# A change to a kernel

A Trainium2 kernel in raw Bass. Each change is traced through the code before it is run; then its result is given, and at the end why.

## The inputs

From the reference program:

~~~python
kernel_name = 'mk_adaln_d1_jaxref_r8_0240f4'
_drawn_inputs = setup_inputs
def setup_inputs(seed: int=0):
    np.random.seed(seed)
    _w = jnp.asarray
    def _L0_attn_setup():
        import jax, jax.numpy as jnp
        import numpy as np
        N_LAYER = 12
        N_HEAD = 16
        N_EMBD = 128
        key = jax.random.key(seed)
        k0, k1, k2 = jax.random.split(key, 3)
        B, T, C = (4, 256, N_EMBD)
        inputs_embeds = jax.random.normal(k0, (B, T, C), dtype=jnp.float32)
        Wqkv = jax.random.normal(k1, (N_LAYER, 3 * C, C), dtype=jnp.float32) * 0.0002
        bqkv = jnp.zeros((N_LAYER, 3 * C), dtype=jnp.float32)
        Wproj = jax.random.normal(k2, (N_LAYER, C, C), dtype=jnp.float32) * 0.0002
        bproj = jnp.zeros((N_LAYER, C), dtype=jnp.float32)
        return {'inputs_embeds': inputs_embeds, 'Wqkv': Wqkv, 'bqkv': bqkv, 'Wproj': Wproj, 'bproj': bproj}
    _L0_attn_in = _L0_attn_setup()
    def _L0_ffn_setup():
        import jax, jax.numpy as jnp
        import numpy as np
        TOP_K = 2
        EPS = 1e-09
        key = jax.random.key(seed)
        ks = jax.random.split(key, 6)
        B, T, D, H, E = (4, 256, 128, 256, 8)
        x = jax.random.normal(ks[0], (B, T, D), dtype=jnp.float32)
        Wg = jax.random.normal(ks[1], (E, D), dtype=jnp.float32) * 0.02
        W1 = jax.random.normal(ks[2], (E, 2 * H, D), dtype=jnp.float32) * 0.02
        b1 = jax.random.normal(ks[3], (E, 2 * H), dtype=jnp.float32) * 0.02
        Wo = jax.random.normal(ks[4], (D, H), dtype=jnp.float32) * 0.02
        bo = jax.random.normal(ks[5], (D,), dtype=jnp.float32) * 0.02
        return {'x': x, 'Wg': Wg, 'W1': W1, 'b1': b1, 'Wo': Wo, 'bo': bo}
    _L0_ffn_in = _L0_ffn_setup()
    _L0_c = _w((lambda *s: np.random.randn(*s).astype(np.float32) * 0.05)(8, 128))
    _L0_wmod = _w((lambda *s: np.random.randn(*s).astype(np.float32) * 0.05)(128, 6 * 128) * 128 ** (-0.5))
    _d = {'L0_attn_inputs_embeds': _L0_attn_in['inputs_embeds'], 'L0_attn_Wqkv': _L0_attn_in['Wqkv'], 'L0_attn_bqkv': _L0_attn_in['bqkv'], 'L0_attn_Wproj': _L0_attn_in['Wproj'], 'L0_attn_bproj': _L0_attn_in['bproj'], 'L0_ffn_Wg': _L0_ffn_in['Wg'], 'L0_ffn_W1': _L0_ffn_in['W1'], 'L0_ffn_b1': _L0_ffn_in['b1'], 'L0_ffn_Wo': _L0_ffn_in['Wo'], 'L0_ffn_bo': _L0_ffn_in['bo'], 'L0_c': _L0_c, 'L0_wmod': _L0_wmod}
    _x0 = _d['L0_attn_inputs_embeds']
    _d['L0_attn_inputs_embeds'] = jax.random.normal(jax.random.fold_in(jax.random.key(seed), 1), (8, 256, 128), dtype=_x0.dtype)
    del _x0
    return _d
def setup_inputs(seed=0):
    import zlib
    import numpy as np
    out = dict(_drawn_inputs(seed))
    spreads = {'L0_attn_bqkv': (0.0, 0.8), 'L0_attn_bproj': (0.0, 0.1)}
    factors = {'L0_attn_Wqkv': 8.0,
     'L0_attn_Wproj': 8.0,
     'L0_ffn_Wg': 8.0,
     'L0_ffn_W1': 8.0,
     'L0_ffn_b1': 23.559,
     'L0_ffn_Wo': 8.0,
     'L0_ffn_bo': 26.937}
    for name, (base, spread) in spreads.items():
        noise = np.random.default_rng([zlib.crc32(name.encode()), seed]).standard_normal(out[name].shape)
        drawn = base * np.exp(spread * noise) if base else spread * noise
        out[name] = jnp.asarray(drawn.astype(out[name].dtype))
    for name, factor in factors.items():
        out[name] = (out[name] * factor).astype(out[name].dtype)
    return out
~~~

## The kernel

This version passes the check below. Parts that the changes do not touch are left out, as marked.

~~~python
from contextlib import ExitStack
import numpy as np
import concourse.bass as bass
from concourse import mybir
P = 128
ALU = mybir.AluOpType
ACT = mybir.ActivationFunctionType
AX = mybir.AxisListType
F32 = mybir.dt.float32
F32R = mybir.dt.float32r
LN_EPS = 1e-5
TOPK_EPS = 1e-9
N_HEAD = 16
MIN_GATE = 0.25
def adaln_attention_moe(nc, x, w_layer, b_kv, wg_t, w1_t, b1_t, wo_t, bo_row, c_t, wmod, consts, sel, out):
    NTOK, C = x.shape
    L = w_layer.shape[0]
    E = wg_t.shape[1]
    H1 = w1_t.shape[2]
    HID = H1 // 2
    NJ = HID // P
    B = c_t.shape[1]
    NT = NTOK // P
    TPB = NT // B
    NP = B // 2
    TPP = 2 * TPB
    CH = TPP * P
    assert C == P and CH == 512 and NJ == 2 and L % 2 == 0 and L > 2
    with ExitStack() as ctx:
        def sb(name, shape, dt=F32):
            return ctx.enter_context(nc.sbuf_tensor(name, shape, dt))
        def sem(name):
            return ctx.enter_context(nc.semaphore(name))
        def f32(ap):
            return ap.bitcast(F32)
        bank = ctx.enter_context(nc.psum_tensor("bank", [P, NP, 512], F32))
        half = ctx.enter_context(nc.psum_tensor("half", [P, NP, 512], F32))
        spread_banks, out_bank, back_bank = half[:, 0:2], half[:, 2, :], half[:, 3, :]
        last_out, last_back = (half[:, 2, :], half[:, 0, :]), (half[:, 3, :], half[:, 1, :])
        FRONT, REAR = range(0, NP // 2), range(NP // 2, NP)
        const_sb = sb("const_sb", [P, 3 * P + E])
        ident, center, head_mask = (const_sb[:, i * P:(i + 1) * P] for i in range(3))
# ... lines 43 to 46 left out
        x_sb = sb("x_sb", [P, NT, P])
# ... lines 48 to 53 left out
        b1_sb = sb("b1_sb", [P, E, H1 // P])
# ... lines 55 to 68 left out
        sign2, negated, size2 = sb("sign2", [P, 2, B]), sb("negated", [P, 2, B]), sb("size2", [P, 2, B])
        gates = sb("gates", [P, 2, B])
# ... lines 71 to 80 left out
        t_first = sb("t_first", [P, B, P])
        t_whole = t_first[:].rearrange("p (q b) c -> p q (b c)", b=2)
        t_hi = sb("t_hi", [P, NP, 2 * P], F32R)
        t_lo = sb("t_lo", [P, NP, 2 * P], F32R)
        kv = sb("kv", [P, NP, 2, 2 * P])
        q_t = sb("q_t", [P, NP, 2 * P])
        gv = sb("gv", [P, NP, 2 * P])
# ... lines 88 to 94 stand in the diff
        h_hi = sb("h_hi", [P, NTOK], F32R)
        h_lo = sb("h_lo", [P, NTOK], F32R)
        score = sb("score", [P, NT, E])
        work = sb("work", [P, 5, NT, E])
        small = sb("small", [P, 8, NT])
        comb = sb("comb", [P, NT, 2 * E])
# ... lines 101 to 110 stand in the diff
        names = """w_in bkv_in w_ready out_ready out_stored consts_built rstd_done mean_rstd_done shift_done
            w_split w1_round w1_ready mv_done eps_done small_in sel_ready w1_in t_ready gm_ready wo_done
# ... lines 113 to 119 stand in the diff
        block = ctx.enter_context(nc.Block())
        def count(layer, p):
            return layer * NP + (p + 1)
        def first_chunk(n):
            return isinstance(n, int) and n == 0
        def chunk(n, size):
            return slice(n * size, (n + 1) * size) if isinstance(n, int) else bass.ds(n * size, size)
        x_in = [sem(f"x_in{p}") for p in range(NP)]
        @block.sync
        def _(sp):
            def load_x(p):
                sp.dma_start(x_sb[:, p * TPP:(p + 1) * TPP, :],
                             x[p * CH:(p + 1) * CH].rearrange("(t p) c -> p t c", p=P)).then_inc(x_in[p], 16)
# ... lines 133 to 161 left out
            for b in range(2):
                sp.wait_ge(S["out_ready"], NP + b)
                tiles = slice((NP - 1) * TPP + b * TPB, (NP - 1) * TPP + (b + 1) * TPB)
# ... lines 165 to 168 left out
        def _(pool):
# ... lines 170 to 172 left out
            def make_rstd(p, mv_sem, eps_sem, rstd_sem):
                tiles = slice(p * TPP, (p + 1) * TPP)
                pool.wait_ge(S[mv_sem], (p + 1) * TPP)
                nc.gpsimd.tensor_scalar(var_eps[:, tiles], mean_var[:, tiles, 1], LN_EPS, None,
                                        ALU.add).then_inc(S[eps_sem], 1)
                pool.wait_ge(S[eps_sem], p + 1)
                nc.gpsimd.tensor_tensor(rstd[:, tiles], var_eps[:, tiles], neg_half[:, 0:TPP],
                                        ALU.pow).then_inc(S[rstd_sem], 1)
            def make_shift(p):
                tiles = slice(p * TPP, (p + 1) * TPP)
# ... lines 183 to 223 left out
            for layer in range(E + 2, L):
                pool.wait_ge(S["t_ready"], layer * NP)
                prepare(layer, layer % 2)
            def add_expert(n, e):
                pool.wait_ge(S["gm_ready"], n * E + (e + 1))
                if e == 1:
                    if not first_chunk(n):
                        pool.wait_ge(S["wo_done"], n)
                    nc.gpsimd.tensor_tensor(acc, gm[0], gm[1], ALU.add).then_inc(S["acc_step"], 1)
                else:
                    pool.wait_ge(S["acc_step"], n * (E - 1) + (e - 1))
                    nc.gpsimd.tensor_tensor(acc, acc, gm[e % 4], ALU.add).then_inc(S["acc_step"], 1)
            def minus_mean(p):
                make_rstd(p, "mv2_done", "eps2_done", "rstd2_done")
                tiles = slice(p * TPP, (p + 1) * TPP)
# ... lines 239 to 245 stand in the diff
                pool.wait_ge(S["h_hi_ready"], p + 1)
                toks = slice(p * CH, (p + 1) * CH)
# ... lines 248 to 258 stand in the diff
            add_expert(0, 5)
            rest_h(3)
            add_expert(0, 6)
            add_expert(0, 7)
            def chunk_tail(n):
                for e in range(3, E):
                    add_expert(n, e)
# ... lines 266 to 275 left out
        def _(pe):
# ... lines 277 to 280 left out
            def turn_tiles(dst, tiles):
                for t, tile in enumerate(tiles):
                    last = nc.tensor.transpose(dst[:, t * P:(t + 1) * P], tile, ident)
                return last
            def moments(pairs):
                for p in pairs:
# ... lines 287 to 290 left out
                    for b in range(2):
                        for t in range(TPB):
                            tile = w[:, p * TPP + b * TPB + t, :]
                            last = nc.tensor.matmul(half[:, p, b * P:(b + 1) * P], tile, tile,
                                                    start=(t == 0), stop=(t == TPB - 1))
                    last.then_inc(S["gram_mm"], 1)
            WQ, WKV, WP = slice(0, P), slice(P, 3 * P), slice(3 * P, 4 * P)
            def make_kvq(pairs, layer, slot, first=False):
                if pairs is FRONT:
                    pe.wait_ge(S["w_ready"], layer + 1)
                for p in pairs:
# ... lines 302 to 316 left out
                    for b in range(2):
                        last = nc.tensor.matmul(outs[b], t_lo[:, p, b * P:(b + 1) * P], w_hi[:, slot, WKV],
# ... lines 319 to 322 left out
            def make_gv(pairs, layer):
                for p in pairs:
                    pe.wait_ge(S["kv_ready"], count(layer, p))
                    pe.wait_ge(S["q_ready"], count(layer, p))
                    for b in range(2):
                        last = nc.tensor.matmul(half[:, p, (2 + b) * P:(3 + b) * P], gram[:, 2 * p + b, :],
                                                kv[:, p, b, P:2 * P], start=True, stop=True)
                    last.then_inc(S["gv_done"], 1)
            def make_m(pairs, layer):
                for p in pairs:
                    pe.wait_ge(S["gv_ready"], count(layer, p))
                    for b in range(2):
                        last = nc.tensor.matmul(bank[:, p, b * P:(b + 1) * P], kv[:, p, b, 0:P],
                                                gv[:, p, b * P:(b + 1) * P], start=True, stop=True)
                    last.then_inc(S["m_done"], 1)
            def make_s(pairs, layer):
                for p in pairs:
                    pe.wait_ge(S["m_ready"], count(layer, p))
                    for b in range(2):
                        tb = slice(b * P, (b + 1) * P)
                        last = nc.tensor.matmul(bank[:, p, (2 + b) * P:(3 + b) * P], m_heads[:, p, tb],
# ... lines 344 to 367 left out
            for j in range(6):
                last = nc.tensor.matmul(half[:, 0, j * B:(j + 1) * B], wmod_sb[:, j * P:(j + 1) * P], silu_c[:],
                                        start=True, stop=True)
            last.then_inc(S["mod_mm"], 1)
# ... lines 372 to 382 left out
            make_m(REAR, 0)
            with pe.Fori(0, L // 2 - 1) as i:
                for slot in (1, 0):
                    layer_step(i * 2 + (2 - slot), slot)
# ... lines 387 to 394 stand in the diff
                    for t in range(TPP):
                        last = nc.tensor.matmul(half[:, p, t * P:(t + 1) * P], w_t[:, p * TPP + t, :],
# ... lines 397 to 406 stand in the diff
                for t in range(TPP):
                    tile = p * TPP + t
                    last = nc.tensor.matmul(half[:, p, t * E:(t + 1) * E], h_t[:, tile * P:(tile + 1) * P],
                                            wg_sb[:], start=True, stop=True)
                last.then_inc(S["logit_mm"], 1)
            def turn_weights(pairs):
                for p in pairs:
                    turn_tiles(half[0:2 * E, p], [comb[:, p * TPP + t, :] for t in range(TPP)]
                               ).then_inc(S["comb_mm"], 1)
            def hidden(n, e, first=False):
                toks = chunk(n, CH)
                for j in range(NJ):
                    u = e * NJ + j
                    slot = u % 2
                    for half_of, bank_of, used, done in ((NJ + j, 2 * slot, "sig_ready", "b_done"),
# ... lines 422 to 433 stand in the diff
                pe.wait_ge(S["acc_step"], n * (E - 1) + (E - 1))
                for j in range(NJ):
                    nc.tensor.matmul(out_bank, wo_sb[:, j, :], acc[:, j, :], start=(j == 0), stop=False)
                nc.tensor.matmul(out_bank, bo_sb[:], f32(comb_t[:, chunk(n, CH)]), start=False,
                                 stop=True).then_inc(S["wo_done"], 1)
            def back(n):
# ... lines 440 to 479 stand in the diff
            hidden(1, 2)
            spread(1, 2)
            back(0)
# ... lines 483 to 494 stand in the diff
            project(1)
            hidden(2, 2)
            spread(2, 2)
            back(1)
            with pe.Fori(2, NP - 1) as i:
# ... lines 500 to 522 left out
            for b in range(2):
                cols = slice(b * 2 * P, (b + 1) * 2 * P)
                for j in range(NJ):
                    last = nc.tensor.matmul(last_out[b][:, 0:2 * P], wo_sb[:, j, :], gm[(E - 1) % 4][:, j, cols],
# ... lines 527 to 533 left out
        def _(act):
# ... lines 535 to 539 left out
            def tokens(p):
                act.wait_ge(S["shift_done"], p + 1)
                for t in range(p * TPP, (p + 1) * TPP):
                    nc.scalar.activation(w[:, t, :], x_sb[:, t, :], ACT.Identity, bias=shift[:, t:t + 1],
                                         scale=rstd[:, t:t + 1]).then_inc(S["w_act"], 1)
# ... lines 545 to 554 left out
            def copy_q(pairs, layer, slot):
                for p in pairs:
                    act.wait_ge(S["q_done"], count(layer, p))
                    nc.scalar.activation(q_t[:, p, :], half[:, p, 0:2 * P], ACT.Identity,
                                         bias=b_mean[:, slot, 0:1]).then_inc(S["q_ready"], 1)
            def copy_gv(pairs, layer):
                for p in pairs:
                    act.wait_ge(S["gv_done"], count(layer, p))
                    nc.scalar.activation(gv[:, p, :], half[:, p, 2 * P:4 * P], ACT.Copy).then_inc(S["gv_ready"], 1)
            def round_s(pairs, layer):
                for p in pairs:
                    act.wait_ge(S["s_done"], count(layer, p))
                    nc.scalar.activation(s_hi[:, p, :], bank[:, p, 2 * P:4 * P],
                                         ACT.Copy).then_inc(S["s_hi_ready"], 1)
            def round_t(pairs, layer):
                for p in pairs:
# ... lines 571 to 587 stand in the diff
                copy_gv(FRONT, layer)
                round_t(REAR, layer - 1)
                copy_q(REAR, layer, slot)
                round_s(FRONT, layer)
                copy_gv(REAR, layer)
                if not last:
# ... lines 594 to 596 left out
            nc.scalar.activation(w_hi[:, 0, :], w_raw[:, 0, 0:WCOLS], ACT.Copy).then_inc(S["w_split"], 1)
# ... lines 598 to 600 left out
            first_t_hi([1])
            tokens(2)
            act.wait_ge(S["bias_ready"], 1)
            copy_q(FRONT, 0, 0)
# ... lines 605 to 610 stand in the diff
            round_t(FRONT, 0)
            with act.Fori(0, L // 2 - 1) as i:
                for slot in (1, 0):
                    layer_step(i * 2 + (2 - slot), slot)
            layer_step(L - 1, 1, last=True)
            def copy_gain(pairs):
                for p in pairs:
                    act.wait_ge(S["tg_mm"], p + 1)
                    nc.scalar.activation(tg[:, 2 * p:2 * p + 2, :],
                                         half[:, p, 0:2 * P].rearrange("p (b c) -> p b c", b=2),
                                         ACT.Copy).then_inc(S["tg_ready"], 1)
            def modulate(p):
                act.wait_ge(S["h_mm"], p + 1)
                for b in range(2):
                    i_b = 2 * p + b
                    toks = slice(i_b * TPB * P, (i_b + 1) * TPB * P)
                    nc.scalar.activation(h_t[:, toks], half[:, p, b * TPB * P:(b + 1) * TPB * P], ACT.Identity,
                                         bias=mod[:, 3, i_b:i_b + 1],
                                         scale=one_cb[:, i_b:i_b + 1]).then_inc(S["h_ready"], 1)
                act.wait_ge(S["h_ready"], 2 * (p + 1))
                nc.scalar.activation(h_hi[:, p * CH:(p + 1) * CH], h_t[:, p * CH:(p + 1) * CH],
                                     ACT.Copy).then_inc(S["h_hi_ready"], 1)
            def exponentials(k, pairs):
# ... lines 634 to 639 stand in the diff
                    slot = u % 2
                    act.wait_ge(S["b_done"], n * (E * NJ) + (u + 1))
                    if not (first_chunk(n) and u < 2):
                        act.wait_ge(S["g_ready"], n * (E * NJ) + (u - 1))
                    nc.scalar.activation(sig[:, slot, :], bank[:, 2 * slot, :], ACT.Sigmoid,
                                         bias=b1_sb[:, e, NJ + j:NJ + j + 1]).then_inc(S["sig_ready"], 1)
            def gate_out(n):
                act.wait_ge(S["wo_done"], n + 1)
                for b in range(2):
                    batch = n * 2 + b
                    col = gates[:, 1, batch:batch + 1] if isinstance(n, int) else gates[:, 1, bass.ds(batch, 1)]
# ... lines 651 to 668 stand in the diff
            sigmoids(0, 4)
            modulate(2)
            sigmoids(0, 5)
            modulate(3)
            sigmoids(0, 6)
            sigmoids(0, 7)
            sigmoids(1, 0)
            sigmoids(1, 1)
            gate_out(0)
# ... lines 678 to 683 stand in the diff
            sigmoids(2, 2)
            with act.Fori(2, NP - 1) as i:
                for e in range(3, E):
                    sigmoids(i, e)
                for e in range(2):
                    sigmoids(i + 1, e)
# ... lines 690 to 693 left out
            for b in range(2):
                act.wait_ge(S["wo_done"], NP + b)
                batch = 2 * (NP - 1) + b
                nc.scalar.activation(ff_t[:, b * 2 * P:(b + 1) * 2 * P], last_out[b][:, 0:2 * P], ACT.Identity,
                                     scale=gates[:, 1, batch:batch + 1]).then_inc(S["ff_ready"], 1)
        @block.vector
        def _(dve):
# ... lines 701 to 706 left out
            def modulation():
# ... lines 708 to 711 left out
                nc.vector.tensor_scalar(one_ca[:], mod[:, 1, :], 1.0, None, ALU.add).then_inc(S["mod_step"], 1)
                nc.vector.tensor_scalar(sa_mean[:], mod[:, 0, :], 1.0 / P, None, ALU.mult).then_inc(S["mod_step"], 1)
            def gains():
                nc.vector.tensor_scalar(one_cb[:], mod[:, 4, :], 1.0, None, ALU.add)
                g2 = mod[:, 2:6:3, :]
                nc.vector.tensor_scalar(sign2[:], g2, 0.0, -0.5, ALU.is_ge, ALU.add)
                nc.vector.tensor_scalar(negated[:], g2, -1.0, None, ALU.mult).then_inc(S["mod_step"], 1)
                dve.wait_ge(S["mod_step"], 3)
                nc.vector.tensor_tensor(size2[:], g2, negated[:], ALU.max).then_inc(S["mod_step"], 1)
                dve.wait_ge(S["mod_step"], 4)
# ... lines 722 to 728 stand in the diff
                                            ALU.mult, ALU.add).then_inc(S["t_made"], 1)
            def copy_gram(pairs):
                for p in pairs:
                    dve.wait_ge(S["gram_mm"], p + 1)
                    nc.vector.tensor_copy(gram[:, 2 * p:2 * p + 2, :],
                                          half[:, p, 0:2 * P].rearrange("p (b c) -> p b c", b=2)
                                          ).then_inc(S["gram_copied"], 1)
            def first_t_lo(pairs):
                for p in pairs:
                    dve.wait_ge(S["t_hi_ready"], p + 1)
                    nc.vector.tensor_tensor(t_lo[:, p, :], t_whole[:, p, :], f32(t_hi[:, p, :]),
                                            ALU.subtract).then_inc(S["t_ready"], 1)
# ... lines 741 to 760 left out
            def grow_t(pairs, layer, slot):
                for p in pairs:
                    dve.wait_ge(S["t_done"], count(layer, p))
                    nc.vector.scalar_tensor_tensor(out=t_whole[:, p, :], in0=half[:, p, 0:2 * P],
                                                   scalar=b_mean[:, slot, 1:2], in1=t_whole[:, p, :],
                                                   op0=ALU.add, op1=ALU.add).then_inc(S["t_grown"], 1)
# ... lines 767 to 831 left out
            def new_tokens(p):
                dve.wait_ge(S["attn_mm"], p + 1)
                nc.vector.tensor_tensor(x1[:, p * TPP:(p + 1) * TPP, :],
                                        half[:, p, :].rearrange("p (t c) -> p t c", t=TPP),
                                        x_sb[:, p * TPP:(p + 1) * TPP, :], ALU.add).then_inc(S["x1_ready"], 1)
                dve.wait_ge(S["x1_ready"], p + 1)
                statistics(x1, p, "stats2_done", "mv2_done")
            def normalise(p):
                dve.wait_ge(S["rstd2_done"], p + 1)
                for t in range(p * TPP, (p + 1) * TPP):
                    nc.vector.tensor_scalar(z[:, t, :], x1[:, t, :], mean_var[:, t, 0:1], rstd[:, t:t + 1],
                                            ALU.subtract, ALU.mult).then_inc(S["z2_dve"], 1)
            def rest_h(p):
                dve.wait_ge(S["h_hi_ready"], p + 1)
                toks = slice(p * CH, (p + 1) * CH)
                nc.vector.tensor_tensor(h_lo[:, toks], h_t[:, toks], f32(h_hi[:, toks]),
                                        ALU.subtract).then_inc(S["h_split"], 1)
            def copy_logits(p):
                dve.wait_ge(S["logit_mm"], p + 1)
                nc.vector.tensor_copy(score[:, p * TPP:(p + 1) * TPP, :],
# ... lines 852 to 860 stand in the diff
                    self.pairs = pairs
                    self.tiles = slice(pairs[0] * TPP, (pairs[-1] + 1) * TPP)
                    self.shape = [P, len(pairs) * TPP, E]
                    self.top, self.total, self.place, self.second, self.two, self.inv = (
                        small[:, k, self.tiles] for k in range(6))
                    self.below, self.score, self.is1, self.is2, self.rest = (
                        work[:, k, self.tiles] for k in range(5))
                    self.logit = score[:, self.tiles]
# ... lines 869 to 970 stand in the diff
            gated(2, 2)
            finish(1)
            with dve.Fori(2, NP - 1) as i:
                for e in range(3, E):
                    gated(i, e)
# ... lines 976 to 980 left out
            for b in range(2):
                dve.wait_ge(S["back_done"], NP + b)
                tiles = slice((NP - 1) * TPP + b * TPB, (NP - 1) * TPP + (b + 1) * TPB)
                nc.vector.tensor_tensor(x1[:, tiles, :],
                                        last_back[b][:, 0:2 * P].rearrange("p (t c) -> p t c", t=TPB),
                                        x1[:, tiles, :], ALU.add).then_inc(S["out_ready"], 1)
# ... lines 987 to 1018 left out
~~~

## The check

Each version is built for the chip and then run in the instruction-level simulator with its race detector on. The run must end, and the outputs must be finite and agree with the reference within bounds. A version can fail by a data race, a semaphore race, a deadlock, NaN or inf, wrong values, a read of memory that it has not written, or a refusal by the build. The simulator fills memory that was never written with NaN and refuses most reads of bytes that still belong to an earlier tile.

## Change 1, to the kernel above

~~~diff
--- before.py
+++ after.py
@@ -88,7 +88,7 @@
         m_heads = sb("m_heads", [P, NP, 2 * P])
         s_hi = sb("s_hi", [P, NP, 2 * P], F32R)
         s_lo = sb("s_lo", [P, NP, 2 * P], F32R)
-        tg_t = sb("tg_t", [P, B, P])
+        ga_diag = sb("ga_diag", [P, B, P])
         tg = gram
         x1 = sb("x1", [P, NT, P])
         h_t = sb("h_t", [P, NTOK])
@@ -101,10 +101,8 @@
         comb_r = sb("comb_r", [P, NT, E], F32R)
         comb_t = sb("comb_t", [2 * E, NTOK], F32R)
         kv_flat = kv[:].rearrange("p q b n -> p (q b n)")
-        x_flat = x_sb[:].rearrange("p t c -> p (t c)")
         sig = kv_flat[:, 0:2 * CH].rearrange("p (s c) -> p s c", s=2)
         ff_t = kv_flat[:, 2 * CH:3 * CH]
-        g = x_flat[:, 0:NJ * CH].rearrange("p (j c) -> p j c", j=NJ)
         acc = gv[:].rearrange("p q n -> p (q n)").rearrange("p (j c) -> p j c", j=NJ)
         gm = [m[:].rearrange("p t c -> p (t c)")[:, k * CH * NJ:(k + 1) * CH * NJ]
               .rearrange("p (j c) -> p j c", j=NJ) for m in (w, w_t) for k in range(2)]
@@ -113,7 +111,7 @@
             acc_step mv2_done eps2_done rstd2_done shift2_done h_hi_ready h_split_rear w_act w_dve bias_ready wt_mm
             mod_copied gram_mm t_hi_ready wt_copied gram_copied kv_done q_done kv_ready q_ready gv_done
             gv_ready m_done m_ready s_done s_hi_ready s_ready t_done wmod_in silu_done mod_mm const_in
-            tg_t_ready tg_mm tg_ready attn_mm z2_dve z2_act h_mm h_ready logit_mm comb_mm sig_ready b_done
+            gates_ready diag_ready tg_mm comb_copied_act tg_ready attn_mm z2_dve z2_act h_mm h_ready logit_mm comb_mm sig_ready b_done
             g_ready a_done cb_done ff_ready back_done h_split comb_split comb_copied c_in silu_sig t_made
             t_grown below_top gate_exp mod_step stats_done x1_ready stats2_done logit_copied gate_step""".split()
         S = {n: sem(n) for n in names}
@@ -239,7 +237,7 @@
                 pool.wait_ge(S["rstd2_done"], p + 1)
                 nc.gpsimd.tensor_tensor(mean_rstd[:, tiles], mean_var[:, tiles, 0], rstd[:, tiles],
                                         ALU.mult).then_inc(S["mean_rstd_done"], 1)
-                pool.wait_ge(S["mean_rstd_done"], NP + (p + 1))
+                pool.wait_ge(S["mean_rstd_done"], NP + (p - NP // 2 + 1))
                 nc.gpsimd.tensor_scalar(shift[:, tiles], mean_rstd[:, tiles], -1.0, None,
                                         ALU.mult).then_inc(S["shift2_done"], 1)
             def rest_h(p):
@@ -248,11 +246,11 @@
                 nc.gpsimd.tensor_tensor(h_lo[:, toks], h_t[:, toks], f32(h_hi[:, toks]),
                                         ALU.subtract).then_inc(S["h_split_rear"], 1)
             for p in FRONT:
-                minus_mean(p)
+                make_rstd(p, "mv2_done", "eps2_done", "rstd2_done")
+            minus_mean(2)
             add_expert(0, 1)
-            minus_mean(2)
+            minus_mean(3)
             add_expert(0, 2)
-            minus_mean(3)
             add_expert(0, 3)
             add_expert(0, 4)
             rest_h(2)
@@ -387,8 +385,11 @@
             layer_step(L - 1, 1)
             def turn_gain(pairs):
                 for p in pairs:
-                    pe.wait_ge(S["tg_t_ready"], p + 1)
-                    turn_tiles(half[:, p], [tg_t[:, 2 * p + b, :] for b in range(2)]).then_inc(S["tg_mm"], 1)
+                    pe.wait_ge(S["t_grown"], count(L - 1, p))
+                    for b in range(2):
+                        last = nc.tensor.matmul(half[:, p, b * P:(b + 1) * P], t_first[:, 2 * p + b, :],
+                                                ga_diag[:, 2 * p + b, :], start=True, stop=True)
+                    last.then_inc(S["tg_mm"], 1)
             def attend(pairs):
                 for p in pairs:
                     pe.wait_ge(S["tg_ready"], p + 1)
@@ -397,10 +398,10 @@
                                                 tg[:, 2 * p + t // TPB, :], start=True, stop=True)
                     last.then_inc(S["attn_mm"], 1)
             def turn_z(p):
-                if p == 1:
-                    pe.wait_ge(S["z2_dve"], TPP)
+                if p in FRONT:
+                    pe.wait_ge(S["z2_dve"], TPP * (p + 1))
                 else:
-                    pe.wait_ge(S["z2_act"], TPP * (1 if p == 0 else p))
+                    pe.wait_ge(S["z2_act"], TPP * (p - NP // 2 + 1))
                 turn_tiles(half[:, p], [z[:, p * TPP + t, :] for t in range(TPP)]).then_inc(S["h_mm"], 1)
             def logits(p):
                 pe.wait_ge(S["h_ready"], 2 * (p + 1))
@@ -422,12 +423,14 @@
                                                          (j, 2 * slot + 1, "g_ready", "a_done")):
                         if not (first_chunk(n) and u < 2):
                             pe.wait_ge(S[used], n * (E * NJ) + (u - 1))
-                        if done == "a_done" and j == NJ - 1 and not (first_chunk(n) and e < 2):
+                        if done == "a_done" and j == NJ - 1 and not isinstance(n, int):
                             pe.wait_ge(S["gm_ready"], n * E + (e - 1))
                         cols = slice(half_of * P, (half_of + 1) * P)
                         split_mm(bank[:, bank_of, :], w1_hi[:, e, cols], w1_lo[:, e, cols],
                                  h_hi[:, toks], h_lo[:, toks]).then_inc(S[done], 1)
             def spread(n, e):
+                if isinstance(n, int) and not (first_chunk(n) and e < 2):
+                    pe.wait_ge(S["gm_ready"], n * E + (e - 1))
                 nc.tensor.matmul(spread_banks[:, e % 2, :], sel_r[:, e, :], comb_t[:, chunk(n, CH)],
                                  start=True, stop=True).then_inc(S["cb_done"], 1)
             def project(n):
@@ -440,40 +443,45 @@
                 pe.wait_ge(S["ff_ready"], n * 2 + 2)
                 turn_tiles(back_bank, [ff_t[:, t * P:(t + 1) * P] for t in range(TPP)]
                            ).then_inc(S["back_done"], 1)
+            pe.wait_ge(S["diag_ready"], 1)
             turn_gain(FRONT)
             make_s(REAR, L - 1)
             attend(FRONT)
             make_t(REAR, L - 1, 1)
+            turn_gain(REAR)
+            attend(REAR)
             pe.wait_ge(S["small_in"], 80)
             turn_z(0)
             turn_z(1)
             logits(0)
             logits(1)
-            turn_gain(REAR)
             pe.wait_ge(S["w1_ready"], E)
             pe.wait_ge(S["h_split"], 1)
-            hidden(0, 0)
+            for e in range(3):
+                hidden(0, e)
             pe.wait_ge(S["comb_split"], 1)
             turn_weights(FRONT)
             pe.wait_ge(S["sel_ready"], 1)
-            pe.wait_ge(S["comb_copied"], 2)
+            pe.wait_ge(S["comb_copied"], 1)
             spread(0, 0)
-            for e in range(1, E):
+            pe.wait_ge(S["comb_copied_act"], 1)
+            spread(0, 1)
+            hidden(0, 3)
+            spread(0, 2)
+            spread(0, 3)
+            for e in range(4, E):
                 hidden(0, e)
                 spread(0, e)
-                if e == 1:
-                    attend(REAR)
-                if e == 3:
+                if e == 4:
                     turn_z(2)
-                if e == 4:
+                if e == 5:
                     turn_z(3)
-                if e == 5:
+                if e == 6:
                     logits(2)
-                if e == 6:
-                    logits(3)
             pe.wait_ge(S["h_split"], 2)
             hidden(1, 0)
             spread(1, 0)
+            logits(3)
             hidden(1, 1)
             spread(1, 1)
             project(0)
@@ -483,12 +491,12 @@
             for e in range(3, E):
                 hidden(1, e)
                 spread(1, e)
-                if e == 5:
+                if e == 6:
                     pe.wait_ge(S["comb_split"], 2)
                     pe.wait_ge(S["out_ready"], 1)
                     turn_weights(REAR)
             pe.wait_ge(S["h_split_rear"], 2)
-            pe.wait_ge(S["comb_copied"], NP)
+            pe.wait_ge(S["comb_copied_act"], NP - 1)
             for e in range(2):
                 hidden(2, e)
                 spread(2, e)
@@ -571,17 +579,10 @@
                     act.wait_ge(S["t_grown"], count(layer, p))
                     nc.scalar.activation(t_hi[:, p, :], t_whole[:, p, :], ACT.Copy).then_inc(S["t_hi_ready"], 1)
             def normalise(p):
-                act.wait_ge(S["shift2_done"], p + 1)
+                act.wait_ge(S["shift2_done"], p - NP // 2 + 1)
                 for t in range(p * TPP, (p + 1) * TPP):
                     nc.scalar.activation(z[:, t, :], x1[:, t, :], ACT.Identity, bias=shift[:, t:t + 1],
                                          scale=rstd[:, t:t + 1]).then_inc(S["z2_act"], 1)
-            def gain_t(pairs):
-                for p in pairs:
-                    act.wait_ge(S["t_grown"], count(L - 1, p))
-                    for b in range(2 * p, 2 * p + 2):
-                        last = nc.scalar.activation(tg_t[:, b, :], t_first[:, b, :], ACT.Copy,
-                                                    scale=gates[:, 0, b:b + 1])
-                    last.then_inc(S["tg_t_ready"], 1)
             def layer_step(layer, slot, last=False):
                 copy_q(FRONT, layer, slot)
                 round_s(REAR, layer - 1)
@@ -605,6 +606,10 @@
             copy_gv(FRONT, 0)
             first_t_hi(REAR)
             copy_wt(REAR)
+            act.wait_ge(S["gates_ready"], 1)
+            for b in range(B):
+                last = nc.scalar.activation(ga_diag[:, b, :], ident, ACT.Copy, scale=gates[:, 0, b:b + 1])
+            last.then_inc(S["diag_ready"], 1)
             copy_q(REAR, 0, 0)
             round_s(FRONT, 0)
             copy_gv(REAR, 0)
@@ -634,6 +639,11 @@
                 tiles = slice(pairs[0] * TPP, (pairs[-1] + 1) * TPP)
                 act.wait_ge(S["below_top"], k + 1)
                 nc.scalar.activation(work[:, 1, tiles], work[:, 0, tiles], ACT.Exp).then_inc(S["gate_exp"], 1)
+            def copy_weights(pairs):
+                for p in pairs:
+                    act.wait_ge(S["comb_mm"], p + 1)
+                    nc.scalar.activation(comb_t[:, p * CH:(p + 1) * CH], half[0:2 * E, p, :],
+                                         ACT.Copy).then_inc(S["comb_copied_act"], 1)
             def sigmoids(n, e):
                 for j in range(NJ):
                     u = e * NJ + j
@@ -651,18 +661,15 @@
                     nc.scalar.activation(ff_t[:, b * TPB * P:(b + 1) * TPB * P],
                                          out_bank[:, b * TPB * P:(b + 1) * TPB * P], ACT.Identity,
                                          scale=col).then_inc(S["ff_ready"], 1)
-            gain_t(FRONT)
+            copy_gain(FRONT)
             round_s(REAR, L - 1)
-            copy_gain(FRONT)
-            normalise(0)
+            copy_gain(REAR)
             modulate(0)
             modulate(1)
             exponentials(0, FRONT)
-            gain_t(REAR)
-            copy_gain(REAR)
-            sigmoids(0, 0)
-            sigmoids(0, 1)
-            sigmoids(0, 2)
+            for e in range(3):
+                sigmoids(0, e)
+            copy_weights([1])
             normalise(2)
             sigmoids(0, 3)
             normalise(3)
@@ -678,6 +685,7 @@
             exponentials(1, REAR)
             for e in range(2, E):
                 sigmoids(1, e)
+            copy_weights(REAR)
             sigmoids(2, 0)
             sigmoids(2, 1)
             gate_out(1)
@@ -722,7 +730,7 @@
                 nc.vector.tensor_scalar(negated[:], size2[:], MIN_GATE, 2.0, ALU.max,
                                         ALU.mult).then_inc(S["mod_step"], 1)
                 dve.wait_ge(S["mod_step"], 5)
-                nc.vector.tensor_tensor(gates[:], sign2[:], negated[:], ALU.mult)
+                nc.vector.tensor_tensor(gates[:], sign2[:], negated[:], ALU.mult).then_inc(S["gates_ready"], 1)
             def first_t(pairs):
                 for b in range(2 * pairs[0], 2 * pairs[-1] + 2):
                     nc.vector.tensor_scalar(t_first[:, b, :], center, one_ca[:, b:b + 1], sa_mean[:, b:b + 1],
@@ -852,9 +860,10 @@
                                       half[:, p, 0:TPP * E].rearrange("p (t e) -> p t e", e=E)
                                       ).then_inc(S["logit_copied"], 1)
             step = [0]
-            def done(ins):
+            def noted(ins):
                 step[0] += 1
                 ins.then_inc(S["gate_step"], 1)
+            def after_noted():
                 dve.wait_ge(S["gate_step"], step[0])
             class Router:
                 def __init__(self, pairs):
@@ -869,102 +878,190 @@
                     self.ranks = rank[:, None, :].broadcast_to(self.shape)
                 def spread(self, column):
                     return column[:, :, None].broadcast_to(self.shape)
-                def first_place(self, below, where):
-                    done(nc.vector.scalar_tensor_tensor(out=where, in0=below, scalar=0.0, in1=self.ranks,
-                                                        op0=ALU.is_ge, op1=ALU.mult))
-                    done(nc.vector.tensor_reduce(self.place, where, AX.X, ALU.max))
-                    done(nc.vector.tensor_tensor(where, where, self.spread(self.place), ALU.is_equal))
-                def find_first(self):
+                def largest(self):
                     dve.wait_ge(S["logit_copied"], self.pairs[-1] + 1)
-                    done(nc.vector.tensor_reduce(self.top, self.logit, AX.X, ALU.max))
+                    noted(nc.vector.tensor_reduce(self.top, self.logit, AX.X, ALU.max))
+                def below_largest(self):
+                    after_noted()
                     nc.vector.tensor_tensor(self.below, self.logit, self.spread(self.top),
                                             ALU.subtract).then_inc(S["below_top"], 1)
+                def rank_top(self, below, where):
+                    noted(nc.vector.scalar_tensor_tensor(out=where, in0=below, scalar=0.0, in1=self.ranks,
+                                                         op0=ALU.is_ge, op1=ALU.mult))
+                def first_rank(self, where):
+                    after_noted()
+                    noted(nc.vector.tensor_reduce(self.place, where, AX.X, ALU.max))
+                def mark_first(self, where):
+                    after_noted()
+                    noted(nc.vector.tensor_tensor(where, where, self.spread(self.place), ALU.is_equal))
+                def rank_first(self):
                     dve.wait_ge(S["below_top"], 1 if self.pairs is FRONT else 2)
-                    self.first_place(self.below, self.is1)
-                def find_second(self):
-                    done(nc.vector.scalar_tensor_tensor(out=self.rest, in0=self.is1, scalar=-3e38,
-                                                        in1=self.logit, op0=ALU.mult, op1=ALU.add))
-                    done(nc.vector.tensor_reduce(self.second, self.rest, AX.X, ALU.max))
-                    done(nc.vector.tensor_tensor(self.rest, self.rest, self.spread(self.second), ALU.subtract))
-                    self.first_place(self.rest, self.is2)
-                def weigh(self, k):
-                    dve.wait_ge(S["gate_exp"], k + 1)
+                    self.rank_top(self.below, self.is1)
+                def drop_first(self):
+                    after_noted()
+                    noted(nc.vector.scalar_tensor_tensor(out=self.rest, in0=self.is1, scalar=-3e38,
+                                                         in1=self.logit, op0=ALU.mult, op1=ALU.add))
+                def second_largest(self):
+                    after_noted()
+                    noted(nc.vector.tensor_reduce(self.second, self.rest, AX.X, ALU.max))
+                def below_second(self):
+                    after_noted()
+                    noted(nc.vector.tensor_tensor(self.rest, self.rest, self.spread(self.second), ALU.subtract))
+                def rank_second(self):
+                    after_noted()
+                    self.rank_top(self.rest, self.is2)
+                def sum_all(self):
+                    dve.wait_ge(S["gate_exp"], 1 if self.pairs is FRONT else 2)
                     nc.vector.tensor_reduce(self.total, self.score, AX.X, ALU.add)
-                    done(nc.vector.tensor_tensor(self.is1, self.is1, self.is2, ALU.add))
-                    done(nc.vector.tensor_tensor(self.is1, self.is1, self.score, ALU.mult))
-                    done(nc.vector.tensor_reduce(self.two, self.is1, AX.X, ALU.add))
-                    done(nc.vector.scalar_tensor_tensor(out=self.two, in0=self.total, scalar=TOPK_EPS,
-                                                        in1=self.two, op0=ALU.mult, op1=ALU.add))
-                    done(nc.vector.reciprocal(self.inv, self.two))
-                    done(nc.vector.tensor_tensor(self.is1, self.is1, self.spread(self.inv), ALU.mult))
-                    done(nc.vector.tensor_copy(comb_r[:, self.tiles], self.is1))
+                def mark_both(self):
+                    after_noted()
+                    noted(nc.vector.tensor_tensor(self.is1, self.is1, self.is2, ALU.add))
+                def score_both(self):
+                    after_noted()
+                    noted(nc.vector.tensor_tensor(self.is1, self.is1, self.score, ALU.mult))
+                def sum_both(self):
+                    after_noted()
+                    noted(nc.vector.tensor_reduce(self.two, self.is1, AX.X, ALU.add))
+                def divisor(self):
+                    after_noted()
+                    noted(nc.vector.scalar_tensor_tensor(out=self.two, in0=self.total, scalar=TOPK_EPS,
+                                                         in1=self.two, op0=ALU.mult, op1=ALU.add))
+                def invert(self):
+                    after_noted()
+                    noted(nc.vector.reciprocal(self.inv, self.two))
+                def weigh(self):
+                    after_noted()
+                    noted(nc.vector.tensor_tensor(self.is1, self.is1, self.spread(self.inv), ALU.mult))
+                def round_weights(self):
+                    after_noted()
+                    noted(nc.vector.tensor_copy(comb_r[:, self.tiles], self.is1))
+                def split_weights(self):
+                    after_noted()
                     nc.vector.tensor_copy(comb[:, self.tiles, 0:E], f32(comb_r[:, self.tiles]))
                     nc.vector.tensor_tensor(comb[:, self.tiles, E:2 * E], self.is1, f32(comb_r[:, self.tiles]),
                                             ALU.subtract).then_inc(S["comb_split"], 1)
-            def copy_weights(pairs):
-                for p in pairs:
-                    dve.wait_ge(S["comb_mm"], p + 1)
-                    nc.vector.tensor_copy(comb_t[:, p * CH:(p + 1) * CH], half[0:2 * E, p, :]
-                                          ).then_inc(S["comb_copied"], 1)
-            def gated(n, e):
-                if not (first_chunk(n) and e == 0):
-                    dve.wait_ge(S["gm_ready"], n * E + e)
-                for j in range(NJ):
-                    u = e * NJ + j
-                    slot = u % 2
-                    dve.wait_ge(S["a_done"], n * (E * NJ) + (u + 1))
-                    dve.wait_ge(S["sig_ready"], n * (E * NJ) + (u + 1))
-                    nc.vector.scalar_tensor_tensor(out=g[:, j, :], in0=bank[:, 2 * slot + 1, :],
-                                                   scalar=b1_sb[:, e, j:j + 1], in1=sig[:, slot, :],
-                                                   op0=ALU.add, op1=ALU.mult).then_inc(S["g_ready"], 1)
+            def copy_weights(p):
+                dve.wait_ge(S["comb_mm"], p + 1)
+                nc.vector.tensor_copy(comb_t[:, p * CH:(p + 1) * CH], half[0:2 * E, p, :]
+                                      ).then_inc(S["comb_copied"], 1)
+            def gate(n, e, j):
+                if j == 0:
+                    if e >= 4:
+                        dve.wait_ge(S["acc_step"], n * (E - 1) + max(e - 4, 1))
+                    elif not first_chunk(n):
+                        dve.wait_ge(S["acc_step"], n * (E - 1) + (1 if e == 3 else e - 3))
+                u = e * NJ + j
+                slot = u % 2
+                dve.wait_ge(S["a_done"], n * (E * NJ) + (u + 1))
+                dve.wait_ge(S["sig_ready"], n * (E * NJ) + (u + 1))
+                nc.vector.scalar_tensor_tensor(out=gm[e % 4][:, j, :], in0=bank[:, 2 * slot + 1, :],
+                                               scalar=b1_sb[:, e, j:j + 1], in1=sig[:, slot, :],
+                                               op0=ALU.add, op1=ALU.mult).then_inc(S["g_ready"], 1)
+            def weight(n, e):
                 dve.wait_ge(S["g_ready"], n * (E * NJ) + (e * NJ + NJ))
                 dve.wait_ge(S["cb_done"], n * E + (e + 1))
-                if e >= 4:
-                    dve.wait_ge(S["acc_step"], n * (E - 1) + max(e - 4, 1))
-                elif not first_chunk(n):
-                    dve.wait_ge(S["acc_step"], n * (E - 1) + (1 if e == 3 else e - 3))
                 cb = spread_banks[:, e % 2, None, :].broadcast_to([P, NJ, CH])
-                nc.vector.tensor_tensor(gm[e % 4], g, cb, ALU.mult).then_inc(S["gm_ready"], 1)
+                nc.vector.tensor_tensor(gm[e % 4], gm[e % 4], cb, ALU.mult).then_inc(S["gm_ready"], 1)
+            def gated(n, e):
+                for j in range(NJ):
+                    gate(n, e, j)
+                weight(n, e)
             def finish(n):
                 dve.wait_ge(S["back_done"], n + 1)
                 tiles = chunk(n, TPP)
                 nc.vector.tensor_tensor(x1[:, tiles, :], back_bank.rearrange("p (t c) -> p t c", t=TPP),
                                         x1[:, tiles, :], ALU.add).then_inc(S["out_ready"], 1)
             new_tokens(0)
+            grow_t(REAR, L - 1, 1)
             new_tokens(1)
+            normalise(0)
             normalise(1)
             rest_h(0)
-            grow_t(REAR, L - 1, 1)
             copy_logits(0)
             copy_logits(1)
             front = Router(FRONT)
-            front.find_first()
-            front.find_second()
-            front.weigh(0)
-            copy_weights(FRONT)
-            gated(0, 0)
+            front.largest()
+            front.below_largest()
+            front.rank_first()
             rest_h(1)
-            gated(0, 1)
+            front.first_rank(front.is1)
+            front.mark_first(front.is1)
+            front.drop_first()
+            front.second_largest()
+            front.below_second()
+            front.rank_second()
+            gate(0, 0, 0)
+            front.first_rank(front.is2)
+            front.mark_first(front.is2)
+            front.sum_all()
+            front.mark_both()
+            gate(0, 0, 1)
+            front.score_both()
+            front.sum_both()
+            front.divisor()
+            gate(0, 1, 0)
+            front.invert()
+            front.weigh()
+            front.round_weights()
+            gate(0, 1, 1)
+            front.split_weights()
+            gate(0, 2, 0)
+            gate(0, 2, 1)
+            copy_weights(0)
+            weight(0, 0)
+            weight(0, 1)
+            gate(0, 3, 0)
+            gate(0, 3, 1)
+            weight(0, 2)
             new_tokens(2)
-            gated(0, 2)
+            weight(0, 3)
+            gated(0, 4)
             new_tokens(3)
-            for e in range(3, E):
+            for e in range(5, E):
                 gated(0, e)
             rear = Router(REAR)
             copy_logits(2)
+            gated(1, 0)
             copy_logits(3)
-            gated(1, 0)
-            gated(1, 1)
-            rear.find_first()
-            gated(1, 2)
+            gate(1, 1, 0)
+            rear.largest()
+            gate(1, 1, 1)
+            rear.below_largest()
+            weight(1, 1)
+            rear.rank_first()
+            gate(1, 2, 0)
+            rear.first_rank(rear.is1)
+            gate(1, 2, 1)
+            rear.mark_first(rear.is1)
+            weight(1, 2)
+            rear.drop_first()
             finish(0)
-            rear.find_second()
-            gated(1, 3)
-            rear.weigh(1)
-            gated(1, 4)
-            gated(1, 5)
-            copy_weights(REAR)
-            gated(1, 6)
+            rear.second_largest()
+            gate(1, 3, 0)
+            rear.below_second()
+            gate(1, 3, 1)
+            rear.rank_second()
+            weight(1, 3)
+            rear.first_rank(rear.is2)
+            gate(1, 4, 0)
+            rear.mark_first(rear.is2)
+            rear.sum_all()
+            gate(1, 4, 1)
+            rear.mark_both()
+            weight(1, 4)
+            rear.score_both()
+            gate(1, 5, 0)
+            rear.sum_both()
+            gate(1, 5, 1)
+            rear.divisor()
+            weight(1, 5)
+            rear.invert()
+            gate(1, 6, 0)
+            rear.weigh()
+            gate(1, 6, 1)
+            rear.round_weights()
+            weight(1, 6)
+            rear.split_weights()
             gated(1, 7)
             gated(2, 0)
             gated(2, 1)
~~~

### Trace

1. The hunks in order.
- `tg_t` becomes `ga_diag` [P,B,P] (SBUF).
- The `x_flat` and `g` views of `x_sb` go; products move to `gm[...]`, over `w` and `w_t`.
- Names: `tg_t_ready` goes; `gates_ready`, `diag_ready`, `comb_copied_act` come.
- Pool: the `mean_rstd_done` target changes; FRONT runs only `make_rstd`; order becomes `minus_mean(2)`, expert 1, `minus_mean(3)`, expert 2.
- PE: `turn_gain` becomes a matmul with `ga_diag`; `turn_z` counts change; `gm_ready` wait moves to `spread` for fixed n; REAR attention moves up; `hidden` runs three experts ahead; `logits(3)` and `turn_weights(REAR)` move.
- ACT: `shift2_done` target shifts; `gain_t` goes; the diagonal is built; `copy_weights` added; `normalise(0)` leaves.
- DVE: `gates_ready` increment; router split into steps; `gated` split into `gate` and `weight`; the order is rewritten.

2. `turn_gain`: does the matmul give the old value? Output[m,n] = sum over k of t_first[k,m]*ga_diag[k,n] = t[n,m]*gate[n]. The old path scaled partition n by `gates[:, 0, b]` and transposed, which is the same number. Both operands are fp32 in SBUF, and the output is 256 columns of `half[:, p]`, inside one bank. `ga_diag` is written by ACT after `gates_ready` and read after `diag_ready >= 1`, whose increment is on the last of eight ACT instructions of a strict FIFO queue. `t_first` and the bank are free after `t_grown`.

3. REAR attention: PE runs `make_t(REAR)`, then `turn_gain(REAR)`, which needs `grow_t(REAR)` on DVE. That follows `new_tokens(0)`, which needs only `attend(FRONT)`, earlier on PE. ACT's `copy_gain(FRONT)`, `round_s(REAR)`, `copy_gain(REAR)` match this. DVE's split of `s_lo` lies in omitted lines. No cycle shows in what is printed.

4. `turn_z`: DVE runs `normalise(0)` and `normalise(1)`, so `z2_dve` reads 4 then 8, matching `TPP * (p + 1)`. ACT runs p=2 and p=3, so `z2_act` is 4 then 8, matching `p - NP // 2 + 1` with NP=4. `mean_rstd_done` starts phase two at 4; `minus_mean(2)` raises it to 5 and waits for 5; p=3 uses 6. `shift2_done` is 1 for p=2 and 2 for p=3. The counts agree.

5. `gm` aliases: TPP=4, so `gm[2]` is `w_t` tiles 0-7 and `gm[3]` tiles 8-15. Can `gate(0, 3, 0)` overwrite tiles 8-11 while `attend(REAR)` reads them? It waits `a_done >= 7`, from `hidden(0, 3)`, issued on PE after that attention. The Trainium skill's TensorE page states that matmuls complete in program order, so the overwrite is ordered.

6. Spread banks: `spread(0, 0)` writes `half[:, 0]` after `comb_copied >= 1`, and `spread(0, 1)` writes `half[:, 1]` after `comb_copied_act >= 1`. `spread(0, 2)` waits `gm_ready >= 1`, which is `weight(0, 0)`. `spread(0, 3)` waits 2. Each reuse follows its reader.

7. First three experts: PE's `hidden(0, 2)` reaches u=5 and needs `g_ready >= 4`, from `gate(0, 1, 1)`. DVE has issued that before `split_weights`, and ACT's `sigmoids(0, 1)` feeds it. DVE then does `gate(0, 2, 0)` and `gate(0, 2, 1)`, needing `sig_ready` 5 and 6 from `sigmoids(0, 2)`. `comb_split` is raised, PE turns the weights, DVE copies p=0, and ACT copies p=1. All engines get past this point, with `sig_ready` at 6.

8. What does ACT do next? Its order is:
`copy_weights([1])`, `normalise(2)`, `sigmoids(0, 3)`, `normalise(3)`.
`normalise(2)` begins with `act.wait_ge(S["shift2_done"], p - NP // 2 + 1)`, target 1. Who gives that 1? FRONT no longer runs `minus_mean`, so the first increment is in Pool's `minus_mean(2)`. That starts with `make_rstd(2, ...)`, which waits `mv2_done >= (p + 1) * TPP` = 12. The increments up to 12 come from `statistics(x1, 2, ...)`, the tail of DVE's `new_tokens(2)`. The body of `statistics` is not printed, but its call carries `mv2_done`, and `new_tokens(0)` and `new_tokens(1)` account for the targets 4 and 8.

9. Where is `new_tokens(2)` on DVE? The printed order after `copy_weights(0)` is `weight(0, 0)`, `weight(0, 1)`, `gate(0, 3, 0)`, `gate(0, 3, 1)`, `weight(0, 2)`, `new_tokens(2)`. For `gate(0, 3, 0)`, u = 3*2+0 = 6, and it executes `dve.wait_ge(S["sig_ready"], n * (E * NJ) + (u + 1))`, target 7. Does anything supply a seventh `sig_ready`? ACT increments it once per j: `sigmoids(0, 0)` through `sigmoids(0, 2)` give 6. The seventh is the first instruction pair of `sigmoids(0, 3)`, behind `normalise(2)` on the same queue.

10. The loop closes: ACT at `shift2_done >= 1` needs Pool; Pool at `mv2_done >= 12` needs DVE; DVE at `sig_ready >= 7` needs ACT. Could one of them be bypassed? ACT waits are in its own in-order stream, and Pool has nothing left between `make_rstd(1)` and `minus_mean(2)` that helps. PE cannot help either: it can issue `hidden(0, 3)` up to `a_done` 8, since the u=7 waits need `sig_ready` and `g_ready` only at 6, then `spread(0, 2)`, `spread(0, 3)`. In `hidden(0, 4)`, u=8 needs `sig_ready >= 7` and stops too. The old order had `new_tokens(2)` right after `gated(0, 1)`, before any need of expert 3's sigmoid, so this cycle is new.

11. Remaining places, briefly. `add_expert(0, 1)` now sits behind `minus_mean(2)`, and `gated(0, 4)` needs `acc_step >= 1`; had step 10 not blocked, `new_tokens(2)` precedes `gated(0, 4)` and this would clear. `new_tokens(3)` precedes expert 5, while ACT's `normalise(3)` precedes `sigmoids(0, 4)`. DVE's `gated(0, 4)` needs `sig_ready >= 9`, from `sigmoids(0, 4)`, and stands before `new_tokens(3)`, which `normalise(3)` needs for `mv2_done >= 16`. That is a second cycle of the same form. The final `comb_copied_act` target NP-1=3 matches the copies of p=1, 2, 3.

12. Weighing: arithmetic, aliases and bank reuse hold where printed. The cycle of step 10 depends on queue order and counts alone, so it is met on every schedule, and before the second cycle. No output is reached before it. The forecast is a hang with ACT at `shift2_done`, Pool at `mv2_done`, and DVE at `sig_ready`.

Verdict before the run: it deadlocks (chance of passing: 3 in 100).

### Result

The version deadlocked.

~~~text
DeadlockException: Deadlock detected!
simulate(): machine quiescent with 54 timeline(s) still parked — deadlock:
  core 0 I-1049: parked on SemWait { wait: SyncWait { sync_type: semaphore, id: 164, ant_name: Some("sig_ready"), wait_mode: sem_ge_imm, wait_value: Some(7), wait_reg: None }, receive_overhead_ns: 29 }
  core 0 I-1072: parked on Device
~~~

## Trying a fix

Steps 10 and 11 found it. `sig_ready` 7 fits DVE's `gate(0, 3, 0)` and PE's `hidden(0, 4)`; I-1049 names neither engine, and only two of 54 parked timelines are printed. Both `new_tokens` calls must precede the gates whose sigmoids wait behind `normalise`.

~~~diff
--- before.py
+++ after.py
@@ -1011,11 +1011,11 @@
             weight(0, 0)
             weight(0, 1)
+            new_tokens(2)
             gate(0, 3, 0)
             gate(0, 3, 1)
             weight(0, 2)
-            new_tokens(2)
             weight(0, 3)
+            new_tokens(3)
             gated(0, 4)
-            new_tokens(3)
             for e in range(5, E):
                 gated(0, e)
~~~

`new_tokens(2)` needs only `attn_mm` 3, so `mv2_done` reaches 12 before expert 3's gate; `new_tokens(3)` brings 16 before expert 4's. Pool passes `add_expert(0, 1)` between them, since `weight(0, 1)` has given `gm_ready` 2. Counts and space are unchanged, and banks 2 and 3 stay untouched until `turn_z`. The left-out lines and a later race that the hang hid remain the risk, a moderate one. Chance of passing: 84 in 100.

The patched version passed the check.

The pass confirms that the two DVE moves suffice in the simulator; the patched version was not run on a chip. The patch cures the fault, and neither move was tested alone. It gives up the change's placing of `new_tokens(2)` behind expert 3's gates and of `new_tokens(3)` behind `gated(0, 4)`. "must precede" holds only for the ACT order as printed: by the counts, ACT's `sigmoids(0, 3)` and `sigmoids(0, 4)` could move ahead of `normalise(2)` and `normalise(3)` instead.

## Why change 1 failed

The deciding rule comes from the code: an engine's wait holds back what follows in its stream, and here the missing increment lies behind such a wait. Before the change, ACT already had `normalise(2)` ahead of `sigmoids(0, 3)`. DVE's `new_tokens(2)` before `gated(0, 2)`, and `new_tokens(3)` before expert 3, protected that order. The cycle rests on queue order and counts alone, so a chip would hang as well (not run).

The trace in hindsight. The forecast of a hang was right, and step 10 decided it; its side count on PE also holds. The second cycle, in step 11, was real in the failing order but was never reached. The patched version does not have it, since `new_tokens(3)` now precedes `gated(0, 4)`. Step 8 inferred the `mv2_done` increments from the call to `statistics`, whose body is left out; the deadlock and the pass fit that. Step 3 also leaned partly on left-out lines, and the patched version bears it out as far as the check goes.

To carry over. When work on one in-order queue is hoisted past another task, list for each hoisted wait the increment it needs, and check that no earlier wait on the producing queue depends, directly or through other engines, on the task that was passed.
